# A change to a kernel

A Trainium2 kernel in raw Bass. Each change is traced through the code before it is run; then its result is given, and at the end why.

## The inputs

The reference program's inputs, by name, type and shape:

~~~text
x: float32 [256, 1024]
src: int32 [8192]
dst: int32 [8192]
L0_gnn_W_hh: float32 [2048, 1024]
L0_gnn_b_hh: float32 [1024]
L0_gnn_W_oo: float32 [2048, 1024]
L0_gnn_b_oo: float32 [1024]
L0_gnn_W_ho: float32 [2048, 1024]
L0_gnn_b_ho: float32 [1024]
L0_gnn_W_a: float32 [1024, 1]
L0_gnn_b_a: float32 [1]
L0_gnn_W_hn: float32 [2048, 1024]
L0_gnn_b_hn: float32 [1024]
L0_gnn_W_on: float32 [2048, 1024]
L0_gnn_b_on: float32 [1024]
L0_ffn_hasher_w: float32 [32, 1024]
L0_ffn_keys: float32 [256, 32]
L0_ffn_values_down: float32 [256, 1024, 32]
L0_ffn_values_up: float32 [256, 32, 1024]
L0_ffn_scale: float32 [1]
~~~

## The kernel

This version passes the check below. Parts that the changes do not touch are left out, as marked.

~~~python
from contextlib import ExitStack
import concourse.bass as bass
from concourse import mybir
from concourse.alu_op_type import AluOpType as ALU
F32 = mybir.dt.float32
F32R = mybir.dt.float32r
BF16 = mybir.dt.bfloat16
F16 = mybir.dt.float16
I32 = mybir.dt.int32
U32 = mybir.dt.uint32
ACT = mybir.ActivationFunctionType
RMAX = bass.bass_isa.ReduceOp.max
P = 128
N = 256
NT = N // P
D = 1024
C = D // P
HALF = 512
NH = 64
# ... lines 20 to 22 left out
ET = E // P
HEAD = 6
FIRST_TILE = [0, 1, HEAD]
JT = ET - HEAD
NBK = 16
# ... lines 28 to 38 stand in the diff
GX = 16
NG = XP // GX
UNIT = 4096
WUNITS = 20
SLOT_W = WUNITS // 2
# ... lines 44 to 47 left out
def gnn_ffn(nc, x, src, dst, W_hh, b_hh, W_oo, b_oo, W_ho, b_ho, W_a, b_a, W_hn, b_hn, W_on, b_on,
            hasher_w, keys, values_down, values_up, scale, out):
    ctx = ExitStack()
    with ctx:
        def sb(name, shape, dt=F32, where=ctx):
            return where.enter_context(nc.sbuf_tensor(name, shape, dt))
        def sem(name):
            return ctx.enter_context(nc.semaphore(name))
        raw = sb("raw", [P, 2, UNIT])
        whi = sb("whi", [P, 2, UNIT], F32R)
        wlo = sb("wlo", [P, 2, UNIT], F32R)
        with ExitStack() as beneath:
            ring = sb("ring", [P, 2, 4, P], F32R, beneath)
        with ExitStack() as beneath:
            keep = sb("keep", [P, 4, JT], F32, beneath)
# ... lines 63 to 67 left out
        iota = sb("iota", [P, N])
        iota16 = sb("iota16", [P, N], F16)
        node = sb("node", [P, 2])
        block_pos = sb("block_pos", [P, 4])
# ... lines 72 to 84 left out
        segmax = sb("segmax", [P, N])
        segall = sb("segall", [P, N])
        logit = sb("logit", [P, COLS])
        peak = sb("peak", [P, COLS])
        ex = sb("ex", [P, COLS])
        ex_16 = sb("ex_16", [P, COLS], F16)
        ex_lo = sb("ex_lo", [P, COLS])
# ... lines 92 to 99 stand in the diff
        mv = sb("mv", [P, NT, 2])
        ln = sb("ln", [P, 5, NT])
        with ExitStack() as first:
            ohx = sb("ohx", [P, 2, 8, P], F32R, first)
            idx_b = sb("idx_b", [P, 2, HEAD * P], I32, first)
            chunk_row = sb("chunk_row", [P, 2, CHUNK, P], F16, first)
            chunk_col = sb("chunk_col", [P, 2, CHUNK, 2 * WN], F16, first)
        with ExitStack() as routing:
            sim = sb("sim", [P, NT, XP], F32, routing)
            rtmp = sb("rtmp", [P, 2, XP], F32, routing)
            gT_last_hi = sb("gT_last_hi", [P, BLOCKS, N], F32R, routing)
            gT_last_lo = sb("gT_last_lo", [P, BLOCKS, N], F32R, routing)
        pen = sb("pen", [P, WN, NH], BF16)
        oh_src = sb("oh_src", [P, WN, NH], F16)
        with ExitStack() as early:
# ... lines 115 to 137 stand in the diff
        src_rows = tab_src[:].rearrange("p b n -> p (b n)")
        dst_rows = tab_dst[:].rearrange("p b n -> p (b n)")
        feat_hi = tab_dst[:, 0:2, :].rearrange("p a (c e) -> p (a c) e", e=P)
        feat_lo = tab_dst[:, 2:4, :].rearrange("p a (c e) -> p (a c) e", e=P)
        nf_hi, nf_lo = (wlo[:, 1, NT * D * k:NT * D * (k + 1)].rearrange("p (t n) -> p t n", t=NT) for k in range(2))
# ... lines 143 to 147 left out
        with ExitStack() as late:
# ... lines 149 to 154 left out
            junk2 = oh_dst[:, 0, 0:16, :].bitcast(BF16).rearrange("p (s k) n -> p s (k n)", s=4)
# ... lines 156 to 169 left out
        def bank(b, n=1):
            return ps[:, b * HALF:(b + n) * HALF]
# ... lines 172 to 175 left out
        idx_loaded = sem("idx_loaded")
        small_loaded = sem("small_loaded")
        edge_loaded = sem("edge_loaded")
# ... lines 179 to 184 stand in the diff
        consts = sem("consts")
        pool_chain = sem("pool_chain")
        chain = sem("chain")
# ... lines 188 to 196 left out
        feat_done = sem("feat_done")
        feathi_ready = sem("feathi_ready")
        featlo_ready = sem("featlo_ready")
        idx_float = sem("idx_float")
        bucket_ready = sem("bucket_ready")
# ... lines 202 to 210 stand in the diff
        bcast_done = sem("bcast_done")
        win_pen = sem("win_pen")
# ... lines 213 to 218 left out
        smallT = sem("smallT")
        small_ready = sem("small_ready")
# ... lines 221 to 225 left out
        gathered = sem("gathered")
        pen_ready = sem("pen_ready")
# ... lines 228 to 230 left out
        peak_done = sem("peak_done")
# ... lines 232 to 234 left out
        oh_ready = sem("oh_ready")
# ... lines 236 to 268 left out
        unit_source = [rows(w, h, q) for w in (W_hh, W_oo, W_ho) for h in range(2) for q in range(2)]
# ... lines 270 to 284 left out
        block = ctx.enter_context(nc.Block())
        @block.sync
        def _(sp):
            x_v = x.rearrange("(t p) n -> p t n", p=P)
            for t in range(NT):
# ... lines 290 to 305 stand in the diff
                    sp.dma_start(scale_b[:], scale.partition_broadcast(P)).then_inc(small_loaded, 16)
                    sp.dma_start(ba_b[:], b_a.partition_broadcast(P)).then_inc(edge_loaded, 16)
                    sp.wait_ge(norm_ready, NT)
                    sp.dma_start(wa_b, W_a.rearrange("n a -> (n a)").partition_broadcast(P)).then_inc(edge_loaded, 16)
            sp.wait_ge(lo_ready[0], 2 * SLOT_W)
            sp.dma_start(raw_down, down_v[:, 0:GX, :]).then_inc(loaded[0], 16)
            with sp.Fori(0, NG - 1) as g:
                sp.wait_ge(lo_ready[0], 2 * g + 2 * (SLOT_W + 1))
                sp.dma_start(raw_down, down_v[:, bass.ds((g + 1) * GX, GX), :]).then_inc(loaded[0], 16)
                sp.wait_ge(lo_ready[1], 2 * g + 2 * SLOT_W)
                sp.dma_start(raw_up[1], up_v[:, bass.ds(g * BLOCKS, BLOCKS), :]).then_inc(loaded[1], 16)
            sp.wait_ge(lo_ready[0], 2 * LAST)
            sp.dma_start(raw_up[0], up_v[:, (NG - 1) * BLOCKS:NG * BLOCKS, :]).then_inc(loaded[0], 16)
            out_v = out.rearrange("(t p) n -> p t n", p=P)
            for n in range(2 * NT):
                t, cols = n // 2, slice((n % 2) * HALF, (n % 2 + 1) * HALF)
                sp.wait_ge(out_ready, n + 1)
                sp.dma_start(out_v[:, t, cols], xt[:, t, cols]).then_inc(stored, 16)
            sp.wait_ge(stored, 16 * 2 * NT)
        @block.gpsimd
        def _(pool):
# ... lines 327 to 330 left out
            def constant(ins):
# ... lines 332 to 337 left out
            constant(nc.gpsimd.affine_select(out=ident[:], in_=ident[:], compare_op=ALU.not_equal, fill=1.0,
                                             base=0, pattern=[[-1, P]], channel_multiplier=1))
# ... lines 340 to 358 left out
            for part in (0, NH):
                constant(nc.gpsimd.iota(rel_neg[part:part + NH, :], pattern=[[0, 1]], base=-1,
                                        channel_multiplier=-1, allow_small_or_imprecise_dtypes=True))
            constant(nc.gpsimd.tensor_copy(ident16[:], ident[:]))
# ... lines 363 to 372 stand in the diff
                last.then_inc(row_ready, 1)
            pool.wait_ge(decoded, 1)
            pool.wait_ge(gathered, HEAD)
            for w in range(WN):
                nc.gpsimd.tensor_scalar(same[:, w % 2, :], iota16[:, 1:NH + 1], slot_idx[:, 1, w:w + 1], None,
                                        ALU.is_equal).then_inc(win_same, 1)
                nc.gpsimd.tensor_scalar(oh_src[:, w, :], iota16[:, 1:NH + 1], slot_idx[:, 0, w:w + 1], None,
                                        ALU.is_equal).then_inc(win_src, 1)
                pool.wait_ge(win_same, w + 1)
                nc.gpsimd.tensor_scalar(pen[:, w, :], same[:, w % 2, :], 1.0, -NEVER,
                                        ALU.subtract, ALU.mult).then_inc(win_pen, 1)
            def pool_lo(s, n, parts=(0, 1), down=False):
                for j in parts:
                    pool.wait_ge(hi_ready[s], 2 * n + j + 1)
                    nc.gpsimd.tensor_tensor(half(wlo, s, j, down), half(raw, s, j, down),
                                            half(whi, s, j, down).bitcast(F32), ALU.subtract)\
                        .then_inc(lo_ready[s], 1)
            pool.wait_ge(seg_done, COLS)
            nc.gpsimd.partition_all_reduce(segall[:], segmax[:], P, RMAX).then_inc(segall_ready, 1)
            for i in range(HEAD):
                nc.gpsimd.tensor_scalar(head_src[:, i, :], iota16[:], idx_col[:, 0, i:i + 1], None,
                                        ALU.is_equal).then_inc(headsrc_ready, 1)
# ... lines 395 to 401 left out
        def _(act):
            for a, ends in enumerate((src, dst)):
                act.dma_start(idx_b[:, a, 0:P], ends[0:P].partition_broadcast(P)).then_inc(first_batch, 16)
            act.dma_start(idx_rows[:, 0, :], src.rearrange("(t p) -> t p", p=P)).then_inc(idx_loaded, 16)
            act.dma_start(idx_rows[:, 1, :], dst.rearrange("(t p) -> t p", p=P)).then_inc(idx_loaded, 16)
            def root(k, first, last):
                act.wait_ge(var_ready, k)
                nc.scalar.activation(ln[:, 1, first:last], ln[:, 0, first:last], ACT.Sqrt).then_inc(root_ready, 1)
            def turn_hi(k):
                for t in range(NT):
                    act.wait_ge(turned, NT * k + t + 1)
                    for to, at, w in token_columns(k, t):
# ... lines 414 to 421 stand in the diff
                        .then_inc(hi_ready[s], 1)
            root(1, 0, NT)
            for t in range(NT):
                act.wait_ge(norm_ready, t + 1)
                nc.scalar.activation(nf_hi[:, t, :], nf[:, t, :], ACT.Copy).then_inc(nfhi_ready, 1)
            hi(0, 0, first=True)
            for h in range(2):
                act.wait_ge(feat_done, h + 1)
                nc.scalar.activation(feat_hi[:, C * h:C * h + C, :].rearrange("p c e -> p (c e)"),
                                     bank(4 + 2 * h, 2), ACT.Copy).then_inc(feathi_ready, 1)
# ... lines 432 to 434 left out
            nc.scalar.activation(bias_hi[:], bias[:], ACT.Copy).then_inc(bias_ready, 1)
# ... lines 436 to 438 left out
            def table_hi(k, h):
                for t in range(NT):
                    if t == 0:
                        act.wait_ge(table_done, 2 * (k - 1) + h + 1)
# ... lines 443 to 455 stand in the diff
                hi(0, 2 * k + 2)
                table_hi(k, 1)
            act.wait_ge(consts, 27)
            for i in range(WN // 2):
# ... lines 460 to 462 left out
                else:
                    act.wait_ge(seg_done, HEAD)
                nc.scalar.activation(gap, bank(i % 2), ACT.Abs, bias=rel_neg[:, 0:1]).then_inc(gap_ready, 1)
                act.wait_ge(gap_ready, i + 1)
                if i >= 2:
                    act.wait_ge(gathered, HEAD + 2 * i - 2)
# ... lines 469 to 498 left out
            for t in range(NT):
                nc.scalar.activation(tope[:, t, 0:TOPK], tope[:, t, TOPK:2 * TOPK], ACT.Exp,
                                     accum_out=tsum[:, t, 0:1]).then_inc(tope_ready, 1)
# ... lines 502 to 525 left out
        def _(dve):
            links = [0]
            def link(ins):
                links[0] += 1
                ins.then_inc(chain, 1)
                dve.wait_ge(chain, links[0])
            def lo(s, n, down=False, parts=(0, 1)):
                for j in parts:
                    dve.wait_ge(hi_ready[s], 2 * n + (j + 1))
                    nc.vector.tensor_tensor(half(wlo, s, j, down), half(raw, s, j, down),
                                            half(whi, s, j, down).bitcast(F32), ALU.subtract)\
                        .then_inc(lo_ready[s], 1)
# ... lines 538 to 586 left out
            for h in range(2):
                dve.wait_ge(feathi_ready, h + 1)
                both = slice(C * h, C * h + C)
                nc.vector.tensor_tensor(feat_lo[:, both, :].rearrange("p c e -> p (c e)"), bank(4 + 2 * h, 2),
                                        feat_hi[:, both, :].rearrange("p c e -> p (c e)").bitcast(F32),
                                        ALU.subtract).then_inc(featlo_ready, 1)
            lo(1, 0)
            turn_lo(0)
            def head_onehot(i):
# ... lines 596 to 605 stand in the diff
                link(nc.vector.tensor_scalar(block2[:], ids, float(NH), None, ALU.is_ge))
                for b in (2, 3):
                    link(nc.vector.scalar_tensor_tensor(out=block2[:], in0=ids, scalar=float(b * NH), in1=block2[:],
                                                        op0=ALU.is_ge, op1=ALU.add))
                link(nc.vector.scalar_tensor_tensor(out=bucket[:], in0=block2[:, 1, :], scalar=4.0, in1=block2[:, 0, :],
                                                    op0=ALU.mult, op1=ALU.add))
                nc.vector.tensor_tensor(in_bucket[:], bucket[:].unsqueeze(1).to_broadcast([P, NBK, JT]),
                                        iota16[:, 0:NBK].unsqueeze(2).to_broadcast([P, NBK, JT]), ALU.is_equal)\
                    .then_inc(bucket_ready, 1)
                link(nc.vector.scalar_tensor_tensor(out=keep[:, 0:2, :], in0=block2[:], scalar=-float(NH), in1=ids,
                                                    op0=ALU.mult, op1=ALU.add))
                link(nc.vector.tensor_scalar(keep[:, 0:2, :], keep[:, 0:2, :], 1.0, None, ALU.add))
            def bucket_counts():
                dve.wait_ge(counted, 1)
                link(nc.vector.tensor_copy(count16[:], bank(7)[0:JT, HALF - 2 * NBK:HALF - NBK]))
                nc.vector.tensor_tensor(earlier[:], count16[:].unsqueeze(2).to_broadcast([JT, NBK, JT]),
# ... lines 622 to 646 stand in the diff
                nc.vector.tensor_scalar(slot_i[:, 1, :], slot_i[:, 0, :], 7, None, ALU.arith_shift_right)
# ... lines 648 to 702 stand in the diff
            dve.wait_ge(bias_ready, 1)
            nc.vector.tensor_tensor(bias_lo[:], bias[:], bias_hi[:].bitcast(F32), ALU.subtract).then_inc(bias_ready, 1)
# ... lines 705 to 714 stand in the diff
                    at, b = STACK_HI[q], STACK_BLOCK[q]
                    dve.wait_ge(tabhi_ready, 8 * (k - 1) + 4 * h + q + 1)
                    nc.vector.tensor_tensor(tab[NH - at:P - at, b, :], bank(4 * h + 2 * (q // 2), 2)[at:at + NH, :],
                                            tab[at:at + NH, b, :].bitcast(F32), ALU.subtract).then_inc(tablo_ready, 1)
            def dot(i, q):
                dve.wait_ge(gathered, i + 1)
                nc.vector.scalar_tensor_tensor(out=bank(q, 2), in0=bank(q, 2), scalar=0.0, in1=wa_b[:],
                                               op0=ALU.max, op1=ALU.mult,
                                               accum_out=logit[:, i:i + 1]).then_inc(dot_done, 1)
            def edge_tile(i, q):
# ... lines 725 to 727 left out
                nc.vector.tensor_scalar(pen_head[:], iota[:], idx_col[:, 1, i:i + 1], NEVER,
                                        ALU.not_equal, ALU.mult).then_inc(pen_ready, 1)
                dve.wait_ge(pen_ready, i + 1)
                dve.wait_ge(dot_done, i + 1)
                nc.vector.scalar_tensor_tensor(out=segmax[:], in0=pen_head[:], scalar=logit[:, i:i + 1],
# ... lines 733 to 746 stand in the diff
                edge_tile(i, pair_of(i))
                if i + 2 < HEAD:
                    head_onehot(i + 2)
                chunk_columns(i + 1)
            lo(1, 4)
            for n in range(HEAD + 1, HEAD + 5):
                chunk_columns(n)
            lo(0, 5)
            for n in range(HEAD + 5, CHUNKS):
                chunk_columns(n)
# ... lines 757 to 770 stand in the diff
            for w in range(WN):
                dot(HEAD + w, 2 + 2 * (w % 3))
# ... lines 773 to 795 stand in the diff
            dve.wait_ge(ex_ready, 2)
            link(nc.vector.tensor_copy(ex_hi[:], ex_16[:]))
            nc.vector.tensor_tensor(ex_lo[:], ex[:], ex_hi[:], ALU.subtract).then_inc(ex_split, 1)
            dve.wait_ge(ex_split, 1)
            for i in range(HEAD):
                if i >= 2:
                    dve.wait_ge(head_paired, i - 1)
                for part, e in enumerate((ex_hi, ex_lo)):
                    last = nc.vector.tensor_scalar(head_dst[:, i % 2, part, :], iota16[:], idx_col[:, 1, i:i + 1],
# ... lines 805 to 812 stand in the diff
                                out=oh_dst[:, part, some, :], in0=pen[:, some, :], scalar=0.0,
                                in1=e[:, cols].unsqueeze(2).to_broadcast([P, some.stop - some.start, NH]),
                                op0=ALU.is_equal, op1=ALU.mult)
                        last.then_inc(oh_ready, 1)
# ... lines 817 to 829 left out
            nc.vector.tensor_tensor(zT_lo[:, :, 2 * NH:PADZ], high_cn[:, :, NH:N],
                                    zT_hi[:, :, 2 * NH:PADZ].bitcast(F32), ALU.subtract).then_inc(zlo_ready, 1)
# ... lines 832 to 902 left out
        def _(pe):
# ... lines 904 to 917 left out
            for c in range(C):
# ... lines 919 to 926 left out
                if c % 4 == 3:
                    last.then_inc(feat_done, 1)
            def three(o, a_hi, a_lo, b_hi, b_lo, start, stop):
# ... lines 930 to 932 left out
            def add_bias(o, rows, g, start=True, stop=False):
                cols = slice(g * HALF, (g + 1) * HALF)
                nc.tensor.matmul(o, rows, bias_hi[:, cols], start=start, stop=False)
# ... lines 936 to 948 stand in the diff
                for side, tab in enumerate((tab_src, tab_dst)):
                    for n, b in enumerate(STACK_BLOCK):
# ... lines 951 to 956 left out
                last.then_inc(gathered, 1)
# ... lines 958 to 963 left out
            def rank_edges():
                pe.wait_ge(counts_ready, 1)
                nc.tensor.matmul(bank(7)[:, HALF - NBK:HALF], ones16[0:JT, :], count16[:], start=True, stop=True)
                for k in range(2):
                    some = slice(8 * k, 8 * k + 8)
# ... lines 969 to 973 left out
                last.then_inc(ranked, 1)
            def permute(n):
                pe.wait_ge(row_ready, n + 1)
                pe.wait_ge(col_ready, n + 1)
# ... lines 978 to 981 left out
            def spread(i):
                if i >= 2:
                    pe.wait_ge(gap_ready, i - 1)
                for n in range(4):
                    w, a = 2 * i + n // 2, n % 2
                    last = nc.tensor.matmul(bank(i % 2)[:, n * P:(n + 1) * P],
                                            slot_idx16[:, a, w:w + 1].to_broadcast([P, P]), ident16[:],
# ... lines 989 to 997 stand in the diff
                if k == 2 and h == 1 and c == C // 2 - 1:
                    pe.wait_ge(tablo_ready, 12)
                    pe.wait_ge(decoded, 1)
                    spread(0)
                    spread(1)
            def project(k, h):
# ... lines 1004 to 1007 left out
                def add(c, t):
# ... lines 1009 to 1015 left out
                def ready(c):
                    if c % 2 == 0:
                        pe.wait_ge(lo_ready[c // 4], 2 * (2 * k + h) + (c % 4) // 2 + 1)
# ... lines 1019 to 1038 left out
            for h in range(2):
                for s in range(2):
                    if h == 0:
                        pe.wait_ge(featlo_ready, s + 1)
                    for cc in range(4):
                        if cc % 2 == 0:
                            pe.wait_ge(lo_ready[s], 2 * h + cc // 2 + 1)
# ... lines 1046 to 1060 left out
                last = add_bias(bank(4 + g), sel[:, 0, :], g, start=False, stop=True)
            last.then_inc(gathered, 1)
            pe.wait_ge(turned_lo, NT)
# ... lines 1064 to 1073 stand in the diff
                permute(i - 1)
            pe.wait_ge(dot_done, HEAD - 1)
            project(2, 0)
            for n in range(HEAD - 1 + C, CHUNKS):
                permute(n)
            pe.wait_ge(dot_done, HEAD)
            pe.wait_ge(decoded, 1)
            project(2, 1)
            pe.wait_ge(tablo_ready, 16)
            pe.wait_ge(windows_ready, 1)
            for i in range(WN // 2):
                if i + 2 < WN // 2:
# ... lines 1086 to 1099 stand in the diff
                for g in range(2):
                    add_bias(bank(2 * t + g), sel_cols[:, first:first + P], g)
            def new_nodes(aT_hi, aT_lo, columns, u, first_kind, stop=False, parts=(0, 1)):
                s = u % 2
                tiles = tuple(enumerate(columns[:1] if first_kind else columns[1:]))
                def add(t, at, j):
# ... lines 1106 to 1112 left out
                if stop:
                    for t, at in tiles:
                        for j in parts:
                            if t == 0:
                                pe.wait_ge(lo_ready[s], 2 * (u // 2) + j + 1)
# ... lines 1118 to 1123 left out
                for j in parts:
                    pe.wait_ge(lo_ready[s], 2 * (u // 2) + j + 1)
# ... lines 1126 to 1136 left out
            def pair_head(i):
                pe.wait_ge(headsrc_ready, i + 1)
                pe.wait_ge(headdst_ready, i + 1)
                for b in range(4):
                    for part in range(2):
                        last = nc.tensor.matmul(bank(4, 2)[0:NH, b * N:(b + 1) * N], head_src[:, i, b * NH:(b + 1) * NH],
# ... lines 1143 to 1159 stand in the diff
            for b in range(2):
                last = nc.tensor.matmul(bank(4 + b), sel[0:1, 1, :], sel_cols[0:1, P:P + HALF], start=False, stop=True)
            last.then_inc(paired, 1)
# ... lines 1163 to 1273 left out
~~~

## The check

Each version is built for the chip and then run in the instruction-level simulator with its race detector on. The run must end, and the outputs must be finite and agree with the reference within bounds. A version can fail by a data race, a semaphore race, a deadlock, NaN or inf, wrong values, a read of memory that it has not written, or a refusal by the build. The simulator fills memory that was never written with NaN and refuses most reads of bytes that still belong to an earlier tile.

## Change 1, to the kernel above

~~~diff
--- before.py
+++ after.py
@@ -28,11 +28,12 @@
 WN = JT + NBK
 COLS = HEAD + WN
 CHUNK = 4
+REGS = 8
 CHUNKS = (JT + CHUNK - 1) // CHUNK
 STACK_BASE = (64, 0, 128, 192)
 STACK_HI = (0, 64, 0, 64)
 STACK_BLOCK = (1, 0, 2, 3)
-PARTS = 4
+PART = 16
 XP = 256
 PD = 32
 TOPK = 4
@@ -92,8 +93,7 @@
         idx_col = sb("idx_col", [P, 2, ET])
         slot_idx = sb("slot_idx", [P, 2, WN])
         slot_idx16 = sb("slot_idx16", [P, 2, WN], F16)
-        dst_col = sb("dst_col", [P, COLS])
-        win_base = sb("win_base", [P, WN])
+        bucket_first = sb("bucket_first", [P, NBK])
         scale_b = sb("scale_b", [P, 1])
         ba_b = sb("ba_b", [P, 1])
         stats = sb("stats", [P, NT, 2, 6])
@@ -115,23 +115,26 @@
             idx_rows = sb("idx_rows", [ET, 2, P], I32, early)
             idx_rowf = sb("idx_rowf", [ET, 2, P], F32, early)
             bias = sb("bias", [5, D], F32, early)
-            block2 = sb("block2", [P, 2, JT], F32, early)
-            bucket = sb("bucket", [P, JT], F32, early)
-            in_bucket = sb("in_bucket", [P, NBK, JT], F16, early)
-            count16 = sb("count16", [JT, NBK], F16, early)
-            earlier = sb("earlier", [JT, NBK, JT], F16, early)
-            total = sb("total", [P, NBK], F32, early)
-            windows = sb("windows", [P, 3, NBK], F32, early)
-            place = sb("place", [P, NBK, JT], F32, early)
-            slot = sb("slot", [P, JT], F32, early)
-            slot_i = sb("slot_i", [P, 3, JT], I32, early)
-            win_bucket = sb("win_bucket", [P, 4, WN], F32, early)
         with ExitStack() as edge:
             tab_src = sb("tab_src", [P, 4, D], F32R, edge)
+            with ExitStack() as sorting:
+                block2 = sb("block2", [P, 2, JT], F32, sorting)
+                bucket = sb("bucket", [P, JT], F32, sorting)
+                in_bucket = sb("in_bucket", [P, NBK, JT], F16, sorting)
+                count16 = sb("count16", [JT, NBK], F16, sorting)
+                earlier = sb("earlier", [JT, NBK, JT], F16, sorting)
+                total = sb("total", [P, NBK], F32, sorting)
+                total_i = sb("total_i", [P, NBK], I32, sorting)
+                windows = sb("windows", [P, 3, NBK], F32, sorting)
+                place = sb("place", [P, NBK, JT], F32, sorting)
+                slot = sb("slot", [P, JT], F32, sorting)
+                slot_i = sb("slot_i", [P, 3, JT], I32, sorting)
             tab_dst = sb("tab_dst", [P, 4, D], F32R, edge)
+            chunk_equal = sb("chunk_equal", [P, CHUNK, WN], F16, edge)
         pen_head = segall
         gap = segall[:].bitcast(F16)
         ex_hi = logit
+        win_block = (ex, ex_lo)
         same = peak[:, 0:NH].bitcast(F16).rearrange("p (s n) -> p s n", s=2)
         win_row = win_rows[64:65, :, :]
         head_pick = ohx[:, 1, 0:4, :].rearrange("p a e -> p (a e)")
@@ -179,6 +182,7 @@
         first_batch = sem("first_batch")
         batch_loaded = sem("batch_loaded")
         loaded = [sem(f"loaded{s}") for s in range(2)]
+        loaded_late = [sem(f"loaded_late{s}") for s in range(2)]
         hi_ready = [sem(f"hi_ready{s}") for s in range(2)]
         lo_ready = [sem(f"lo_ready{s}") for s in range(2)]
         used = [sem(f"used{s}") for s in range(2)]
@@ -202,9 +206,12 @@
         counted = sem("counted")
         counts_ready = sem("counts_ready")
         ranked = sem("ranked")
+        rank_out = sem("rank_out")
+        headdst_pool = sem("headdst_pool")
         sorted_ready = sem("sorted_ready")
         windows_ready = sem("windows_ready")
         row_ready = sem("row_ready")
+        equal_ready = sem("equal_ready")
         col_ready = sem("col_ready")
         permuted = sem("permuted")
         decoded = sem("decoded")
@@ -290,16 +297,17 @@
                 sp.dma_start(xt[:, t, :], x_v[:, t, :]).then_inc(x_loaded[t], 16)
             for u in range(WUNITS):
                 s, n = u % 2, u // 2
-                if n:
-                    sp.wait_ge(lo_ready[s], 2 * n)
                 if u == 16:
                     sp.wait_ge(seg_done, COLS)
                     for t in range(NT):
                         sp.dma_start(xt[:, t, :], x_v[:, t, :]).then_inc(x_again, 16)
                     sp.dma_start(hash_w[:], hasher_w).then_inc(hash_loaded, 16)
                     sp.dma_start(keys_n[:], keys.rearrange("(t p) w -> p t w", p=P)).then_inc(hash_loaded, 16)
-                dst_ap = raw[:, s, :].rearrange("p (c n) -> p c n", c=4)
-                sp.dma_start(dst_ap, unit_source[u]).then_inc(loaded[s], 16)
+                for j, there in enumerate((loaded, loaded_late)):
+                    if n:
+                        sp.wait_ge(lo_ready[s], 2 * n - 1 + j)
+                    two = raw[:, s, :].rearrange("p (c n) -> p c n", c=4)[:, 2 * j:2 * j + 2, :]
+                    sp.dma_start(two, unit_source[u][:, 2 * j:2 * j + 2, :]).then_inc(there[s], 16)
                 if u == 1:
                     for q, b in enumerate((b_hh, b_oo, b_ho, b_hn, b_on)):
                         sp.dma_start(bias[q:q + 1, :], b.rearrange("(a n) -> a n", a=1)).then_inc(small_loaded, 16)
@@ -363,10 +371,22 @@
             constant(nc.gpsimd.memset(ones16[:], 1.0))
             constant(nc.gpsimd.affine_select(out=below16[:], in_=ones16[:], compare_op=ALU.is_gt, fill=0.0,
                                              base=0, pattern=[[1, P]], channel_multiplier=-1))
+            def head_destinations(i):
+                if i >= 3:
+                    pool.wait_ge(gathered, i - 1)
+                for b in range(4):
+                    last = nc.gpsimd.tensor_scalar(ohx[:, i % 2, 4 + b, :], idx_b[:, 1, i * P:(i + 1) * P],
+                                                   block_pos[:, b:b + 1], None, ALU.is_equal)
+                last.then_inc(headdst_pool, 1)
+            pool.wait_ge(batch_loaded, 32)
+            head_destinations(1)
+            head_destinations(2)
             pool.wait_ge(sorted_ready, 1)
             for n in range(CHUNKS):
                 if n >= 2:
                     pool.wait_ge(permuted, n - 1)
+                if 1 <= n <= HEAD - 3:
+                    head_destinations(n + 2)
                 for j in range(CHUNK * n, min(CHUNK * n + CHUNK, JT)):
                     last = nc.gpsimd.tensor_scalar(chunk_row[:, n % 2, j % CHUNK, :], iota16[:, 0:P], keep[:, 3, j:j + 1],
                                                    None, ALU.is_equal)
@@ -414,8 +434,8 @@
                         last = nc.scalar.activation(nT_hi[:, :, to:to + w], turned_cn[k][t][:, :, at:at + w], ACT.Copy)
                     last.then_inc(turned_hi, 1)
             def hi(s, n, first=False, down=False, other=False, parts=(0, 1)):
-                act.wait_ge(loaded[s], 16 * n + 16)
                 for j in parts:
+                    act.wait_ge(loaded_late[s] if j and n < SLOT_W else loaded[s], 16 * n + 16)
                     if not first:
                         act.wait_ge(used[s], 2 * n + (0 if other else j - 1))
                     nc.scalar.activation(half(whi, s, j, down), half(raw, s, j, down), ACT.Copy)\
@@ -443,13 +463,22 @@
                     else:
                         act.wait_ge(used[1], 4 * k + 2 * h + 2)
                     act.wait_ge(gathered, FIRST_TILE[k])
-                    act.wait_ge(windows_ready, 1)
+                    if k == 1 and h == 1:
+                        act.wait_ge(sorted_ready, 1)
                     for q in (2 * t, 2 * t + 1):
                         at = STACK_HI[q]
                         nc.scalar.activation((tab_src, tab_dst)[h][at:at + NH, STACK_BLOCK[q], :],
                                              bank(4 * h + 2 * t, 2)[at:at + NH, :], ACT.Copy).then_inc(tabhi_ready, 1)
+            def rank_rows():
+                act.wait_ge(ranked, 1)
+                for k in range(2):
+                    last = nc.scalar.activation(place[:, 8 * k:8 * k + 8, :].rearrange("p k j -> p (k j)"),
+                                                bank(6 + k)[:, 0:8 * JT], ACT.Copy)
+                nc.scalar.activation(total[:], bank(7)[:, HALF - NBK:HALF], ACT.Copy).then_inc(rank_out, 1)
             for k in (1, 2):
                 hi(1, 2 * k)
+                if k == 1:
+                    rank_rows()
                 hi(0, 2 * k + 1)
                 table_hi(k, 0)
                 hi(1, 2 * k + 1)
@@ -596,10 +625,9 @@
                 dve.wait_ge(batch_loaded, 32)
                 if i >= 3:
                     dve.wait_ge(gathered, i - 1)
-                for a in range(2):
-                    for b in range(4):
-                        last = nc.vector.tensor_scalar(ohx[:, i % 2, 4 * a + b, :], idx_b[:, a, i * P:(i + 1) * P],
-                                                       block_pos[:, b:b + 1], None, ALU.is_equal)
+                for b in range(4):
+                    last = nc.vector.tensor_scalar(ohx[:, i % 2, b, :], idx_b[:, 0, i * P:(i + 1) * P],
+                                                   block_pos[:, b:b + 1], None, ALU.is_equal)
                 last.then_inc(head_ready, 1)
             def in_windows():
                 ids = idx_col[:, :, HEAD:ET]
@@ -622,25 +650,20 @@
                                         below16[0:JT, 0:JT].unsqueeze(1).to_broadcast([JT, NBK, JT]), ALU.mult)\
                     .then_inc(counts_ready, 1)
             def places():
-                dve.wait_ge(ranked, 1)
-                link(nc.vector.tensor_scalar(total[:], bank(7)[:, HALF - NBK:HALF], 1.0 / P, None, ALU.mult))
-                link(nc.vector.tensor_tensor(place[:], total[:].unsqueeze(2).to_broadcast([P, NBK, JT]),
-                                             iota[:, 0:JT].unsqueeze(1).to_broadcast([P, NBK, JT]), ALU.is_gt))
-                link(nc.vector.tensor_reduce(total[:], place[:], mybir.AxisListType.X, ALU.add))
+                dve.wait_ge(rank_out, 1)
+                link(nc.vector.tensor_scalar(total_i[:], total[:], float(P - 1), None, ALU.add))
+                link(nc.vector.tensor_scalar(total_i[:], total_i[:], 7, None, ALU.arith_shift_right))
+                link(nc.vector.tensor_copy(total[:], total_i[:]))
                 before = total[:]
                 for n, step in enumerate((1, 2, 4, 8)):
                     now = windows[:, n % 2, :]
                     nc.vector.tensor_copy(now[:, 0:step], before[:, 0:step])
                     link(nc.vector.tensor_tensor(now[:, step:NBK], before[:, step:NBK], before[:, 0:NBK - step], ALU.add))
                     before = now
-                link(nc.vector.tensor_tensor(windows[:, 2, :], before, total[:], ALU.subtract))
-                link(nc.vector.tensor_scalar(total[:], windows[:, 2, :], float(P), None, ALU.mult))
-                for k in range(2):
-                    some = slice(8 * k, 8 * k + 8)
-                    last = nc.vector.tensor_tensor(place[:, some, :],
-                                                   bank(6 + k)[:, 0:8 * JT].rearrange("p (k j) -> p k j", k=8),
-                                                   total[:, some].unsqueeze(2).to_broadcast([P, 8, JT]), ALU.add)
-                link(last)
+                link(nc.vector.tensor_tensor(bucket_first[:], before, total[:], ALU.subtract))
+                link(nc.vector.tensor_scalar(total[:], bucket_first[:], float(P), None, ALU.mult))
+                link(nc.vector.tensor_tensor(place[:], place[:], total[:].unsqueeze(2).to_broadcast([P, NBK, JT]),
+                                             ALU.add))
                 link(nc.vector.tensor_tensor(place[:], place[:], in_bucket[:], ALU.mult))
                 link(nc.vector.tensor_reduce(slot[:], place[:].rearrange("p k j -> p j k"), mybir.AxisListType.X, ALU.add))
                 link(nc.vector.tensor_copy(slot_i[:, 0, :], slot[:]))
@@ -648,55 +671,46 @@
                 link(nc.vector.tensor_scalar(slot_i[:, 2, :], slot_i[:, 0, :], P - 1, None, ALU.bitwise_and))
                 nc.vector.tensor_copy(keep[:, 2:4, :], slot_i[:, 1:3, :]).then_inc(sorted_ready, 1)
             def window_rows():
-                begun = place[:].rearrange("p k j -> p (k j)")
-                for first in range(0, WN, WN // 2):
-                    some = slice(first, first + WN // 2)
-                    these = begun[:, 0:NBK * WN // 2].rearrange("p (w k) -> p w k", k=NBK)
-                    link(nc.vector.tensor_tensor(these, windows[:, 2:3, :].to_broadcast([P, WN // 2, NBK]),
-                                                 iota[:, some].unsqueeze(2).to_broadcast([P, WN // 2, NBK]), ALU.is_le))
-                    link(nc.vector.tensor_reduce(win_bucket[:, 0, some], these, mybir.AxisListType.X, ALU.add))
-                link(nc.vector.tensor_scalar(win_bucket[:, 0, :], win_bucket[:, 0, :], -1.0, None, ALU.add))
-                link(nc.vector.tensor_scalar(win_bucket[:, 1, :], win_bucket[:, 0, :], 4.0, None, ALU.is_ge))
-                for b in (2, 3):
-                    link(nc.vector.scalar_tensor_tensor(out=win_bucket[:, 1, :], in0=win_bucket[:, 0, :],
-                                                        scalar=float(4 * b), in1=win_bucket[:, 1, :],
-                                                        op0=ALU.is_ge, op1=ALU.add))
-                link(nc.vector.scalar_tensor_tensor(out=win_bucket[:, 2, :], in0=win_bucket[:, 1, :], scalar=-4.0,
-                                                    in1=win_bucket[:, 0, :], op0=ALU.mult, op1=ALU.add))
-                link(nc.vector.tensor_scalar(win_bucket[:, 3, :], win_bucket[:, 1, :], float(NH), None, ALU.mult))
-                nc.vector.tensor_scalar(win_base[:], win_bucket[:, 3, :], -1.0, None, ALU.add)
-                nc.vector.tensor_scalar(win_row[:, 0, :], win_bucket[64:65, 2, :], float(D), None, ALU.mult)
-                nc.vector.tensor_scalar(win_row[:, 1, :], win_bucket[64:65, 1, :], float(D), None, ALU.mult)
-                nc.vector.tensor_copy(win_row[:, 2, :], win_bucket[64:65, 3, :])
-                nc.vector.scalar_tensor_tensor(out=win_row[:, 3, :], in0=win_bucket[64:65, 2, :], scalar=float(N),
-                                               in1=win_bucket[64:65, 3, :], op0=ALU.mult, op1=ALU.add)\
-                    .then_inc(windows_ready, 1)
+                numbers = iota[:, 0:WN]
+                kind, block = (t[:, 0:WN] for t in win_block)
+                for o, ks in ((block, (4, 8, 12)), (kind, range(1, NBK))):
+                    for k in ks:
+                        first = bucket_first[:, k:k + 1]
+                        if k == ks[0]:
+                            link(nc.vector.tensor_scalar(o, numbers, first, None, ALU.is_ge))
+                        else:
+                            link(nc.vector.scalar_tensor_tensor(out=o, in0=numbers, scalar=first, in1=o,
+                                                                op0=ALU.is_ge, op1=ALU.add))
+                link(nc.vector.scalar_tensor_tensor(out=kind, in0=block, scalar=-4.0, in1=kind, op0=ALU.mult, op1=ALU.add))
+                kind, block = (t[64:65, 0:WN] for t in win_block)
+                nc.vector.tensor_scalar(win_row[:, 0, :], kind, float(D), None, ALU.mult)
+                nc.vector.tensor_scalar(win_row[:, 1, :], block, float(D), None, ALU.mult)
+                link(nc.vector.tensor_scalar(win_row[:, 2, :], block, float(NH), None, ALU.mult))
+                nc.vector.scalar_tensor_tensor(out=win_row[:, 3, :], in0=kind, scalar=float(N),
+                                               in1=win_row[:, 2, :], op0=ALU.mult, op1=ALU.add).then_inc(windows_ready, 1)
             def chunk_columns(n):
                 dve.wait_ge(sorted_ready, 1)
                 if n >= 2:
                     dve.wait_ge(permuted, n - 1)
-                for j in range(CHUNK * n, min(CHUNK * n + CHUNK, JT)):
-                    for a in range(2):
-                        last = nc.vector.tensor_scalar(chunk_col[:, n % 2, j % CHUNK, a * WN:(a + 1) * WN],
-                                                       iota16[:, 0:WN], keep[:, 2, j:j + 1], keep[:, a, j:j + 1],
-                                                       ALU.is_equal, ALU.mult)
+                first, count = CHUNK * n, min(CHUNK, JT - CHUNK * n)
+                some = slice(first, first + count)
+                equal = chunk_equal[:, 0:count, :]
+                if n:
+                    dve.wait_ge(col_ready, n)
+                nc.vector.tensor_tensor(equal, iota16[:, 0:WN].unsqueeze(1).to_broadcast([P, count, WN]),
+                                        keep[:, 2, some].unsqueeze(2).to_broadcast([P, count, WN]),
+                                        ALU.is_equal).then_inc(equal_ready, 1)
+                dve.wait_ge(equal_ready, n + 1)
+                for a in range(2):
+                    last = nc.vector.tensor_tensor(chunk_col[:, n % 2, 0:count, a * WN:(a + 1) * WN], equal,
+                                                   keep[:, a, some].unsqueeze(2).to_broadcast([P, count, WN]), ALU.mult)
                 last.then_inc(col_ready, 1)
             def decode():
                 dve.wait_ge(permuted, CHUNKS)
                 values = bank(6)[:, 0:2 * WN].rearrange("p (a w) -> p a w", a=2)
                 nc.vector.tensor_copy(slot_idx16[:], values)
-                link(nc.vector.tensor_copy(slot_idx[:], values))
-                nc.vector.tensor_copy(dst_col[:, 0:HEAD], idx_col[:, 1, 0:HEAD])
-                link(nc.vector.scalar_tensor_tensor(out=dst_col[:, HEAD:COLS], in0=slot_idx[:, 1, :], scalar=0.0,
-                                                    in1=win_base[:], op0=ALU.add, op1=ALU.add))
-                link(nc.vector.tensor_scalar(peak[:, 0:WN], slot_idx[:, 1, :], 0.0, -4.0 * N, ALU.is_equal, ALU.mult))
-                nc.vector.tensor_tensor(dst_col[:, HEAD:COLS], dst_col[:, HEAD:COLS], peak[:, 0:WN], ALU.add)\
-                    .then_inc(decoded, 1)
-            for i in (1, 2):
-                if i == 1:
-                    dve.wait_ge(consts, 27)
-                    dve.wait_ge(feat_done, 2)
-                head_onehot(i)
+                nc.vector.tensor_copy(slot_idx[:], values).then_inc(decoded, 1)
+            dve.wait_ge(consts, 27)
             dve.wait_ge(idx_loaded, 32)
             nc.vector.tensor_copy(idx_rowf[:], idx_rows[:]).then_inc(idx_float, 1)
             lo(0, 1)
@@ -705,10 +719,7 @@
             lo(1, 1)
             dve.wait_ge(smallT, 1)
             nc.vector.tensor_copy(idx_col[:].rearrange("p a t -> p (a t)"), bank(6)[:, 0:2 * ET]).then_inc(small_ready, 1)
-            dve.wait_ge(small_ready, 1)
-            in_windows()
             lo(0, 2)
-            bucket_counts()
             def table_lo(k, h):
                 tab = (tab_src, tab_dst)[h]
                 for q in range(4):
@@ -733,14 +744,18 @@
                                                in1=segmax[:], op0=ALU.add, op1=ALU.max).then_inc(seg_done, 1)
             dve.wait_ge(edge_loaded, 32)
             edge_tile(0, pair_of(0))
+            dve.wait_ge(small_ready, 1)
+            in_windows()
+            lo(1, 2)
+            bucket_counts()
+            lo(0, 3)
+            table_lo(1, 0)
+            lo(1, 3)
             places()
             chunk_columns(0)
             chunk_columns(1)
-            window_rows()
-            lo(1, 2)
-            lo(0, 3)
-            table_lo(1, 0)
-            lo(1, 3)
+            head_onehot(1)
+            head_onehot(2)
             lo(0, 4)
             table_lo(1, 1)
             for i in range(1, HEAD):
@@ -757,14 +772,19 @@
             decode()
             table_lo(2, 0)
             lo(1, 5)
+            window_rows()
             lo(0, 6)
             table_lo(2, 1)
-            def window_peak(w):
-                base = dve.value_load(win_row[0:1, 2, w:w + 1], min_val=0, max_val=3 * NH)
+            def block_columns(g):
+                some = slice(g * REGS, min((g + 1) * REGS, WN))
+                return nc.values_load_multi_w_load_instructions(
+                    win_row[0:1, 2, some], engines=[dve.engine], min_val=0, max_val=3 * NH,
+                    skip_runtime_bounds_check_because="three comparisons with 0 or 1 as result, times 64")[1]
+            def window_peak(w, at):
                 dve.wait_ge(win_pen, w + 1)
                 dve.wait_ge(dot_done, HEAD + w + 1)
                 dve.wait_ge(seg_done, HEAD + w)
-                some = segmax[:, bass.ds(base, NH)]
+                some = segmax[:, bass.ds(at, NH)]
                 nc.vector.scalar_tensor_tensor(out=some, in0=pen[:, w, :], scalar=logit[:, HEAD + w:HEAD + w + 1],
                                                in1=some, op0=ALU.add, op1=ALU.max).then_inc(seg_done, 1)
             dve.wait_ge(windows_ready, 1)
@@ -773,23 +793,30 @@
                 if w == 24:
                     lo(1, 6)
                 if w:
-                    window_peak(w - 1)
-            window_peak(WN - 1)
+                    window_peak(w - 1, at)
+                if w % REGS == 0:
+                    columns = block_columns(w // REGS)
+                at = columns[w % REGS]
+            window_peak(WN - 1, at)
             dve.wait_ge(seg_done, COLS)
             link(nc.vector.tensor_scalar(logit[:], logit[:], ba_b[:, 0:1], None, ALU.add))
             dve.wait_ge(segall_ready, 1)
-            def edge_peak(i, s):
-                nc.vector.scalar_tensor_tensor(out=junk2[:, s, :], in0=iota[:], scalar=dst_col[:, bass.ds(i, 1)],
+            for i in range(HEAD):
+                if i >= 4:
+                    dve.wait_ge(peak_done, i - 3)
+                nc.vector.scalar_tensor_tensor(out=junk2[:, i % 4, :], in0=iota[:], scalar=idx_col[:, 1, i:i + 1],
                                                in1=segall[:], op0=ALU.is_equal, op1=ALU.mult,
-                                               accum_out=peak[:, bass.ds(i, 1)]).then_inc(peak_done, 1)
-            for s in range(4):
-                edge_peak(s, s)
-            for first, last, unit in ((1, COLS // 8, 0), (COLS // 8, COLS // 4, 1)):
-                with dve.Fori(first, last) as i:
-                    for s in range(4):
-                        dve.wait_ge(peak_done, 4 * i - 3 + s)
-                        edge_peak(4 * i + s, s)
-                lo(unit, 7)
+                                               accum_out=peak[:, i:i + 1]).then_inc(peak_done, 1)
+            for w in range(WN):
+                if w % REGS == 0:
+                    columns = block_columns(w // REGS)
+                if w in (24, 56):
+                    lo(w // 56, 7)
+                dve.wait_ge(peak_done, HEAD + w - 3)
+                nc.vector.scalar_tensor_tensor(out=junk2[:, (HEAD + w) % 4, 0:NH], in0=iota[:, 1:NH + 1],
+                                               scalar=slot_idx[:, 1, w:w + 1],
+                                               in1=segall[:, bass.ds(columns[w % REGS], NH)], op0=ALU.is_equal,
+                                               op1=ALU.mult, accum_out=peak[:, HEAD + w:HEAD + w + 1]).then_inc(peak_done, 1)
             dve.wait_ge(peak_done, COLS)
             link(nc.vector.tensor_scalar(peak[:], peak[:], ba_b[:, 0:1], None, ALU.add))
             nc.vector.tensor_tensor(peak[:], logit[:], peak[:], ALU.subtract).then_inc(diff_ready, 1)
@@ -805,8 +832,8 @@
                                                    e[:, i:i + 1], ALU.is_equal, ALU.mult)
                 last.then_inc(headdst_ready, 1)
                 if i == 1:
-                    for n in range(PARTS):
-                        some = slice(n * WN // PARTS, (n + 1) * WN // PARTS)
+                    for n in range((WN + PART - 1) // PART):
+                        some = slice(n * PART, min((n + 1) * PART, WN))
                         cols = slice(HEAD + some.start, HEAD + some.stop)
                         for part, e in enumerate((ex_hi, ex_lo)):
                             last = nc.vector.scalar_tensor_tensor(
@@ -936,13 +963,17 @@
                 return nc.tensor.matmul(o, rows, bias_lo[:, cols], start=False, stop=stop)
             w_hi = [whi[:, s, :].rearrange("p (c n) -> p c n", c=4) for s in range(2)]
             w_lo = [wlo[:, s, :].rearrange("p (c n) -> p c n", c=4) for s in range(2)]
-            def gather(q, a, b, src_at, dst_at):
+            def window_values(k, g, most):
+                some = slice(g * REGS, min((g + 1) * REGS, WN))
+                return nc.values_load_multi_w_load_instructions(
+                    win_row[0:1, k, some], engines=[pe.engine], min_val=0, max_val=most,
+                    skip_runtime_bounds_check_because="a count of 0 to 3 of comparisons, times a constant")[1]
+            def gather(q, hot, a, b):
                 for h in range(2):
-                    for n, at in enumerate(src_at):
-                        nc.tensor.matmul(bank(q + h), a[n], src_rows[:, at[h]], start=n == 0, stop=False)
-                    for n, at in enumerate(dst_at):
-                        last = nc.tensor.matmul(bank(q + h), b[n], dst_rows[:, at[h]], start=False,
-                                                stop=n == len(dst_at) - 1)
+                    nc.tensor.matmul(bank(q + h), hot[:, 0, :], src_rows[:, bass.ds(a + h * HALF, HALF)],
+                                     start=True, stop=False)
+                    last = nc.tensor.matmul(bank(q + h), hot[:, 1, :], dst_rows[:, bass.ds(b + h * HALF, HALF)],
+                                            start=False, stop=True)
                 last.then_inc(gathered, 1)
             def gather_head(i):
                 q, oh = 2 * pair_of(i), ohx[:, i % 2, :, :]
@@ -989,9 +1020,9 @@
                                             start=True, stop=True)
                 last.then_inc(bcast_done, 1)
             def between(k, h, c):
-                if k == 1 and h == 0 and c == 1:
+                if k == 1 and h == 0 and c == 3:
                     count_buckets()
-                if k == 1 and h == 0 and c == 3:
+                if k == 1 and h == 0 and c == 6:
                     rank_edges()
                 if k == 2 and h == 0:
                     permute(HEAD - 1 + c)
@@ -1064,10 +1095,11 @@
             pe.wait_ge(small_ready, 1)
             project(1, 0)
             pe.wait_ge(dot_done, 1)
-            pe.wait_ge(sorted_ready, 1)
+            pe.wait_ge(rank_out, 1)
             project(1, 1)
             for i in range(1, HEAD):
                 pe.wait_ge(head_ready, i)
+                pe.wait_ge(headdst_pool, i)
                 if i >= 4:
                     pe.wait_ge(dot_done, 2 if i == 4 else 4)
                 gather_head(i)
@@ -1086,14 +1118,13 @@
                     spread(i + 2)
                 pe.wait_ge(onehot_ready, i + 1)
                 for w in (2 * i, 2 * i + 1):
-                    a = pe.value_load(win_row[0:1, 0, w:w + 1], min_val=0, max_val=3 * D)
-                    b = pe.value_load(win_row[0:1, 1, w:w + 1], min_val=0, max_val=3 * D)
+                    if w % REGS == 0:
+                        a_rows = window_values(0, w // REGS, 3 * D)
+                        b_rows = window_values(1, w // REGS, 3 * D)
                     if w >= 3:
                         pe.wait_ge(dot_done, HEAD + w - 2)
-                    hot = ring[:, i % 2, 2 * (w % 2):2 * (w % 2) + 2, :]
-                    gather(2 + 2 * (w % 3), (hot[:, 0, :],), (hot[:, 1, :],),
-                           ([bass.ds(a + h * HALF, HALF) for h in range(2)],),
-                           ([bass.ds(b + h * HALF, HALF) for h in range(2)],))
+                    gather(2 + 2 * (w % 3), ring[:, i % 2, 2 * (w % 2):2 * (w % 2) + 2, :],
+                           a_rows[w % REGS], b_rows[w % REGS])
             pe.wait_ge(dot_done, COLS)
             sel_cols = sel[:].rearrange("q b n -> q (b n)")
             for t, first in enumerate((3 * P + NH, 4 * P)):
@@ -1143,17 +1174,17 @@
                                                 head_dst[:, i % 2, part, :], start=False, stop=False)
                 last.then_inc(head_paired, 1)
             def pair_windows(n):
-                pe.wait_ge(oh_ready, n + 1)
-                for w in range(n * WN // PARTS, (n + 1) * WN // PARTS):
-                    at = pe.value_load(win_row[0:1, 3, w:w + 1], min_val=0, max_val=3 * N + 3 * NH)
+                pe.wait_ge(oh_ready, n * REGS // PART + 1)
+                columns = window_values(3, n, 3 * N + 3 * NH)
+                for w in range(n * REGS, min((n + 1) * REGS, WN)):
                     for part in range(2):
-                        last = nc.tensor.matmul(bank(4, 2)[0:NH, bass.ds(at, NH)], oh_src[:, w, :],
+                        last = nc.tensor.matmul(bank(4, 2)[0:NH, bass.ds(columns[w % REGS], NH)], oh_src[:, w, :],
                                                 oh_dst[:, part, w, :], start=False, stop=False)
                 return last
             pe.wait_ge(win_src, WN)
             for i in range(2):
                 pair_head(i)
-            for n in range(PARTS):
+            for n in range((WN + REGS - 1) // REGS):
                 pair_windows(n)
             for i in range(2, HEAD):
                 pair_head(i)
~~~

### Trace

1. Hunks in order.
- Constants: adds `REGS = 8`; `PARTS = 4` becomes `PART = 16`.
- SBUF: drops `dst_col` and `win_base`; adds `bucket_first` and `chunk_equal`; moves the sorting buffers from `early` to a nested stack under `tab_dst`; `win_block = (ex, ex_lo)`.
- Semaphores: `loaded_late`, `rank_out`, `headdst_pool`, `equal_ready`.
- SP: unit loads split into halves, and the `lo_ready` wait moved past the `u == 16` block.
- Pool: builds `ohx[:, i % 2, 4:8]`.
- ACT: `hi` waits per half; `table_hi` waits on `sorted_ready` only for k=1, h=1; new `rank_rows`.
- DVE: rewritten `places`, `window_rows`, `chunk_columns`, `decode`, window peaks; `in_windows`, `bucket_counts`, `head_onehot(1)`, `head_onehot(2)` and the `small_ready` wait move later.
- PE: blocked register loads, `count_buckets` and `rank_edges` at c=3 and 6, `rank_out` and `headdst_pool` waits, pairing in eights.

2. Do the split loads keep each half ordered? For n=1 the first half waits `lo_ready[s]` 1 and the second waits 2; at n=9 the values are 17 and 18. `lo` goes j=0 then j=1, after `hi` has read that half. `hi` waits 16n+16 on the semaphore of its own half. After n=9, `loaded[0]` stands at 160, and the first expert load makes 176, the value for n=10. DMA n+1 on a semaphore starts only after n was consumed, so the warning in the Trainium skill's DMA page about two transfers sharing one semaphore is respected.

3. Do the sorting buffers collide with `tab_dst`, which also carries `feat_hi` and `feat_lo`? `in_windows` now runs after `edge_tile(0)`, whose `dot` has `dve.wait_ge(gathered, i + 1)`. PE raises `gathered` to 1 after the feature matmuls, so the reads are over. At the other end, `table_hi(1, 1)` waits `sorted_ready` 1, and `window_rows` now reads `bucket_first`, outside the overlay. `table_hi(1, 0)` writes `tab_src`, which lies over `bias` and `idx_rows`; its `gathered` wait of 1 follows the bias matmuls. E is left out, but 8*JT must fit beside the counts in one bank, so JT is at most 60 and the sorting buffers stay near 10 KiB against 16 KiB.

4. Can ACT, DVE and PE block one another around the ranking? PE at c=3 of `project(1, 0)` needs `in_windows`, which DVE reaches after `gathered` 1. PE at c=4 needs `lo(1, 2)`; ACT issues `hi(1, 2)` before `rank_rows`. DVE then takes `counted`, and PE at c=6 takes `counts_ready` and raises `ranked`. ACT copies banks 6 and 7 and raises `rank_out`; then `hi(0, 3)` proceeds. `project(1, 1)` waits `rank_out` 1 before writing those banks. `lo(1, 3)` precedes `places`, so that wait does not starve PE.

5. Does Pool's half of the one-hots block? `head_destinations(3)` at n=1 waits `gathered` 2, supplied by `gather_head(1)`, which of Pool's builds needs only the first. At n=3, i=5 waits `gathered` 4, supplied by tile 3; `permute(2)` needs row 3, already made at n=2. The slot of tile i was last read by i-2, and the waited count i-1 covers that. `head_pick` uses `ohx[:, 1, 0:4]`, so blocks 4 to 7 do not meet it in the printed lines.

6. Are the new values right? For a count of 129, (129+127)>>7 is 2, as before. `bucket_first` is the exclusive prefix. Counting k=1..15 with first <= w gives the bucket, and counting 4, 8, 12 gives the block, because the firsts never decrease. A padding slot has index 0, and `iota[:, 1:NH + 1]` never equals 0, so its peak is 0. Pairing block n waits n*8//16+1: n=1 gives 1, n=2 gives 2. These agree.

7. Are register values used in time? At w=8 `window_peak(7, at)` is issued before `block_columns(1)`, so the old column is used. `junk2` slot reuse at w=0 waits `peak_done` 3, which covers i=2, the last user of slot 2. How many registers the builder keeps live is not printed.

8. `chunk_equal` is a single buffer: chunk n waits `col_ready` n before overwriting and `equal_ready` n+1 before reading. The kernel thus puts a wait even between DVE instructions that touch the same bytes.

9. The `small_ready` wait was moved, so who orders `idx_col` now? The writer is `nc.vector.tensor_copy(idx_col[:]..., bank(6)[:, 0:2 * ET]).then_inc(small_ready, 1)`. Before, `dve.wait_ge(small_ready, 1)` followed at once. Now come `lo(0, 2)`, the wait `edge_loaded` 32 and `edge_tile(0, pair_of(0))`; only afterwards is there `dve.wait_ge(small_ready, 1)`. Inside `edge_tile(0)`, `pen_head` is computed from `iota` with the pointer scalar `idx_col[:, 1, 0:1]`.

10. Does another wait on the way imply the copy's completion?
- `lo(0, 2)` waits `hi_ready[0]` 5 and 6. ACT gets there from loads gated by `lo_ready[0]` 3 and 4, and from `used`; those come from `lo(0, 1)`, issued before the copy.
- `edge_loaded` hangs on `norm_ready`, earlier still.
- `gathered` 1 comes from PE's first tile, which needs `lo(1, 1)` and `bias_lo`, both issued on DVE before the copy. PE's own `pe.wait_ge(small_ready, 1)` stands after that increment.
- No `link` stands between: `lo` increments `lo_ready` without DVE waiting on it.
Three lines at the head of `edge_tile` and some before PE's increment are left out; the printed ones supply no edge.

11. Does same-engine order suffice? The Trainium skill's VectorE page says the pipeline drain does not make a same-engine read after write safe, and that a pointer scalar can be read stale; it also says one intervening op removed the effect on silicon. The two `lo` instructions do intervene, so values would likely be right. A detector that works by semaphores still sees a write and a read with nothing between them.

12. A remaining place: SP now reloads `xt`, `hash_w` and `keys_n` at `seg_done` COLS without first waiting `lo_ready[0]` 16. Their placement is left out, so nothing printed decides it.

13. Weighing: no deadlock or value fault turned up. The unordered read of `idx_col` by `pen_head` for tile 0 stands on every schedule, by the printed lines, and is met early. The forecast is a data race on `idx_col`; the doubt lies in the left-out lines of `edge_tile` and in how strictly the detector treats one engine's own order.

Verdict before the run: it fails with a data race (chance of passing: 36 in 100).

### Result

The version failed with a data race.

~~~text
RaceCondition: Single-core race (core 0)
READ(idx_col) without proper synchronization with prior op WRITE(idx_col) which is DVE instruction #36, but this READ is only synchronized with DVE instructions through #35.
Prior Instruction I-1230 : DVE TensorCopy wait:S[smallT]>=1 out=[dt.float32@idx_col_set:[[128, 128], [1, 128]]] in=[dt.float32@ps_set+3072:[[4096, 128], [1, 128]]]  update:S[small_ready]++1
Current Instruction I-1238 : DVE TensorScalarPtr out=[dt.float32@segall_set:[[256, 128], [1, 256]]] in=[dt.float32@iota_set:[[256, 128], [1, 256]], dt.float32@idx_col_set+64:[[128, 128], [1, 1]], -300000000000000000000000000000000000000] op0=AluOpType.not_equal reverse0=False op1=AluOpType.mult reverse1=False apply_transpose=False is_tensor_scalar_addr=False is_scalar_tensor_tensor=False is_tensor_tensor_scan=False negate_second_output=False  update:S[pen_ready]++1
~~~

## Trying a fix

Step 9 found this fault, and steps 10 and 11 rule out any cover. I-1230 is DVE #36, the copy that raises `small_ready`; I-1238 is the `pen_head` read through offset 64, `idx_col[:, 1, 0:1]`, covered only through #35. The existing wait must precede `edge_tile(0, pair_of(0))`.

~~~diff
--- before.py
+++ after.py
@@ -744,6 +744,6 @@
                                                in1=segmax[:], op0=ALU.add, op1=ALU.max).then_inc(seg_done, 1)
             dve.wait_ge(edge_loaded, 32)
+            dve.wait_ge(small_ready, 1)
             edge_tile(0, pair_of(0))
-            dve.wait_ge(small_ready, 1)
             in_windows()
             lo(1, 2)
~~~

The copy itself raises `small_ready` earlier on DVE, so the moved wait cannot deadlock, and it covers tile 0 and `in_windows`. The sort stays after the first edge tile, as the change wants. `slot_idx` is covered for DVE through `win_pen`, since Pool waits `decoded` first. The doubt is a race that this one hid, chiefly the reload of `xt`, `hash_w` and `keys_n` at `seg_done` COLS, whose placement is left out. Passing is more likely than not. Chance of passing: 74 in 100.

The patched version passed the check.

The run confirms that ordering tile 0's read after the copy satisfies the check; the patched version was not run on a chip. The patch cures the fault and keeps every hunk of the change. It gives up only the freedom of `edge_tile(0, ...)` to start before the copy completes; the read of `idx_col` inside it needs that order anyway. Placing the wait before `lo(0, 2)` would also do, but would hold those two subtractions. No hunk was tested alone.

## Why change 1 failed

In the passing kernel `dve.wait_ge(small_ready, 1)` stood right after the copy into `idx_col`, so every later DVE read was covered. The deciding rule comes from the message, and the Trainium skill's VectorE page agrees that a same-engine read after a write needs a semaphore. That page also measured that one intervening DVE op removes the stale read. The two instructions of `lo(0, 2)` intervene, so a chip would likely read correctly: not run.

The trace in hindsight. The forecast was right. Steps 9 and 10 decided it: the moved wait, then the search for any other signal that implies the copy. Step 3's bound of 60 holds: the message's row of 128 elements is 2*ET, so ET is 64, JT is 58, and the sorting buffers take 9400 bytes.

Step 10 rested partly on left-out lines at the head of `edge_tile`, step 12 on the unprinted placement of `xt`. The result settles step 13's doubt: for a read after a write, this detector does not accept one engine's queue order alone. Step 12's early reload stands unchanged in the patched version, which the check accepted. Step 7's doubt about live registers was also no obstacle there.

To carry over. When a wait moves together with the block it served, list every other reader of the bytes it covered between the old place and the new one, readers on the writer's own engine included. Where the writer is a compute engine such as DVE here, a wait in between helps only if its signal descends from the write itself or from a later compute instruction or drain of that engine.
